# A change to a kernel

A Trainium2 kernel in raw Bass. Each change is traced through the code before it is run; then its result is given, and at the end why.

## The inputs

From the reference program:

~~~python
kernel_name = 'mk_conv_preact_d4_conv_nchw1024_r4_d56de8'
~~~

The reference program's inputs, by name, type and shape:

~~~text
x: float32 [8, 256, 16, 16]
L0_conv_conv_w: float32 [256, 281]
L0_conv_conv_b: float32 [256]
L1_conv_w_qkv: float32 [24, 8]
L1_conv_b_qkv: float32 [24]
L2_conv_W: float32 [256, 256]
L2_conv_gamma: float32 [1]
L3_conv_gate_w: float32 [8, 256]
L3_conv_w1: float32 [8, 256, 256]
L3_conv_w2: float32 [8, 256, 256]
L3_conv_w3: float32 [8, 256, 256]
~~~

## The kernel

This version passes the check below. Parts that the changes do not touch are left out, as marked.

~~~python
import concourse.bass as bass
from concourse import mybir
from contextlib import ExitStack
def conv_stack_kernel(nc, x, conv_wT, conv_cT, conv_b, qkv_blocks, qk_bias, v_bias, gram_wT, gamma,
                      gate_wT, w13T, w2T, identity, ones, group_ones, edge_mask, expert_rank,
                      before, tables,
                      out):
    fp32, bf16 = mybir.dt.float32, mybir.dt.bfloat16
    ALU, ACT, AX = mybir.AluOpType, mybir.ActivationFunctionType, mybir.AxisListType.X
    AXY = mybir.AxisListType.XY
    B, C, SIDE = x.shape[0], x.shape[1], x.shape[2]
    N = SIDE * SIDE
    P = 128
    H = C // P
    T = B * N
    TILES = T // P
    CH = 512
    NCH = T // CH
    BPC = CH // N
    GROUP = 8
    K = 5
# ... lines 22 to 25 left out
    HEADS, D = 32, C // 32
    PARTS = 3
    KR = PARTS * PARTS * D
    HPG = 4
# ... lines 30 to 38 left out
    E = gate_wT.shape[1]
    TOP = 2
    PAIRS = TOP * TILES
    SLOTS = (TOP * T + E * (P - 1)) // P
    YROWS = T + P
    YR = 4
# ... lines 45 to 47 left out
    gram_dram = nc.dram_tensor("gram_rows", (TILES, P, ROW), fp32, kind="Internal").ap()
    part_dram = nc.dram_tensor("qk_parts", (2, C, PARTS, T), bf16, kind="Internal").ap()
    row_dram = nc.dram_tensor("token_rows", (YROWS, C + E), fp32, kind="Internal").ap()
    y_dram = nc.dram_tensor("pair_rows", (TOP * T + SLOTS * P, C), fp32, kind="Internal").ap()
    ctx = ExitStack()
    with ctx:
        def sb(name, shape, dt=fp32):
            return ctx.enter_context(nc.sbuf_tensor(name, shape, dt))
        def sem(name):
            return ctx.enter_context(nc.semaphore(name))
        def view(t, off, dims, rows=P):
            width = 1
            for s in t.shape[1:]:
                width *= s
            return bass.AP(t, off, [[width, rows]] + [list(d) for d in dims])
        x_res = sb("x_res", [P, H, T])
        x_hat = sb("x_hat", [P, H, T])
        work = sb("work", [P, H * T])
        e_ring = sb("e_ring", [P, ER, UW])
        scratch = sb("scratch", [P, 6144])
        q_stack = sb("q_stack", [KR, HPG, T], bf16)
        k_stack = sb("k_stack", [KR, HPG, T], bf16)
        v_slot = sb("v_slot", [P, B * H, HPG, HPG * D])
        w13_sb = sb("w13_sb", [P, H, E * 2 * C])
        w2_sb = sb("w2_sb", [P, H, E * C])
        conv_wT_sb = sb("conv_wT_sb", [P, H, C])
# ... lines 74 to 80 stand in the diff
        gate_sb = sb("gate_sb", [P, H, E])
        ident = sb("ident", [P, P])
        ident_neg = sb("ident_neg", [P, P], bf16)
        ones_sb = sb("ones_sb", [P, P])
# ... lines 85 to 96 left out
        SPC = H * BPC
        stats = sb("stats", [P, NCH, SPC, 6])
        gn = sb("gn", [P, NCH, 4, SPC])
        gn_tmp = sb("gn_tmp", [P, NCH, SPC])
        m_bf = sb("m_bf", [P, 2, P], bf16)
        ps = ctx.enter_context(nc.psum_tensor("ps", [P, 8, CH], fp32))
        TPC = CH // P
# ... lines 104 to 115 left out
        rest = e_ring[:, 0:2, :].rearrange("p a (s c) -> p (a s) c", s=2)
# ... lines 117 to 131 left out
        y_back = [buf.rearrange("p (t c) -> p t c", t=TILES) for buf in (work[:, :], x_hat[:, :].rearrange("p h t -> p (h t)"))]
        COL = 11 * TILES * E
        POS, HI, LO = (COL + 128 + i * PAIRS for i in range(3))
# ... lines 135 to 139 left out
        GATE = EMPTY + SLOTS
        OWN_GATE = GATE + SLOTS
        AWAY = OWN_GATE + E
        HALF = TILES // 2
# ... lines 144 to 153 stand in the diff
        def bank(i):
            return ps[:, i, :]
        def s_view(off, *dims):
            return view(scratch, off, dims)
        x_in = [sem(f"x_in{c}") for c in range(NCH)]
        first_in, conv_in, consts_in, w_in = sem("first_in"), sem("conv_in"), sem("consts_in"), sem("w_in")
        pool_init = sem("pool_init")
        gn_sums = [sem(f"gn_sums{k}") for k in range(4)]
# ... lines 162 to 168 stand in the diff
        parts_out = [sem(f"parts_out{n}") for n in range(2 * H)]
        cor_done, cor_tr, cor_t_done, y_done, relu_done, x1_done = (
            sem(n) for n in ("cor_done", "cor_tr", "cor_t_done", "y_done", "relu_done", "x1_done"))
        qk_done, part1, rest_done, part2, part3 = (
            sem(n) for n in ("qk_done", "part1", "rest_done", "part2", "part3"))
        v_done, v_stored = sem("v_done"), sem("v_stored")
        stack_in = [sem(f"stack_in{i}") for i in range(HPG)]
        scores_done, max_done, sub_done, exp_done, sum_done, ln_done = (
            sem(n) for n in ("scores_done", "max_done", "sub_done", "exp_done", "sum_done", "ln_done"))
        r_done, norm_done, pv_done = (sem(n) for n in ("r_done", "norm_done", "pv_done"))
        v_slot_ready = [sem(f"v_slot_ready{i}") for i in range(HPG)]
        acc_out, acc_tr, x2_added = (sem(n) for n in ("acc_out", "acc_tr", "x2_added"))
        tr2_done, xt_done, cx_done, cx_out, xx_done, xx_out, o_done, x3_done, xsum_done = (
            sem(n) for n in ("tr2_done", "xt_done", "cx_done", "cx_out", "xx_done", "xx_out", "o_done", "x3_done",
                             "xsum_done"))
        logits_done, logits_read, shifted, gate_exp, comb_done, gate_own, gate_done = (
            sem(n) for n in ("logits_done", "logits_read", "shifted", "gate_exp", "comb_done", "gate_own", "gate_done"))
        h_done, gelu_done, gated_done, gtr_done, gt_done, ye_done, ye_out = (
            sem(n) for n in ("h_done", "gelu_done", "gated_done", "gtr_done", "gt_done", "ye_done", "ye_out"))
        rtr_done, row_done, row_out, zero_out = sem("rtr_done"), sem("row_done"), sem("row_out"), sem("zero_out")
# ... lines 189 to 192 left out
        y_out = [sem(f"y_out{i}") for i in range(YR)]
        y_sum = sem("y_sum")
        xtr_done, xt_out = sem("xtr_done"), sem("xt_out")
        y_in = [sem(f"y_in{b}") for b in range(B)]
# ... lines 197 to 213 left out
        def score_banks(v):
            return ps[:, 2 * (v % SLOT):2 * (v % SLOT) + 2, :]
        def quarter(q):
            return slice((q % 2) * TILES + (q // 2) * HALF, (q % 2) * TILES + (q // 2 + 1) * HALF)
        def later_than(U, k):
# ... lines 219 to 225 stand in the diff
                for h in range(H):
                    sp.dma_start(x_res[:, h, c * CH:(c + 1) * CH].rearrange("p (b n) -> p b n", b=BPC),
                                 x[c * BPC:(c + 1) * BPC, h * P:(h + 1) * P].rearrange("b p y x -> p b (y x)")
                                 ).then_inc(x_in[c], 16)
                if c == 0:
# ... lines 231 to 242 stand in the diff
            for c in range(NCH):
                sp.wait_ge(gram_row, TPC * (c + 1))
                sp.dma_start(gram_dram[c * TPC:(c + 1) * TPC].rearrange("t p r -> p t r"),
                             view(scratch, GST + (c % 2) * TPC * ROW, [[ROW, TPC], [1, ROW]])
                             ).then_inc(gram_out[c], 16)
                sp.wait_ge(gram_out[c], 16)
                skew = bass.AP(gram_dram.tensor, c * TPC * P * ROW, [[ROW + 1, P], [P * ROW, TPC], [1, WIN]])
                sp.dma_start(view(scratch, BAND + c * TPC * WIN, [[WIN, TPC], [1, WIN]]), skew
                             ).then_inc(band_in[c], 16)
# ... lines 252 to 277 stand in the diff
                sp.wait_ge(scores_done, 4 * (i + 1))
                load_stack(1, i)
            for g in range(1, NG - 1):
                for i in range(HPG):
                    sp.wait_ge(scores_done, g * UPG + 4 * (i + 1))
                    load_stack(g + 1, i)
                    sp.dma_start(*weights[(g - 1) * HPG + i]).then_inc(w_in, 16)
            assert (NG - 2) * HPG == len(weights)
            for c in range(NCH):
                sp.wait_ge(row_done, BPC * (c + 1))
                sp.dma_start(row_dram[c * CH:(c + 1) * CH, 0:C].rearrange("(t p) c -> p t c", p=P),
                             rows[:, c * TPC:(c + 1) * TPC]).then_inc(row_out, 16)
            sp.wait_ge(comb_done, 1)
            sp.dma_start(row_dram[0:T, C:C + E].rearrange("(t p) e -> p t e", p=P),
                         s_view(7 * TILES * E, [E, TILES], [1, E])).then_inc(row_out, 16)
# ... lines 293 to 302 stand in the diff
                             x_res[:, :, b * N:(b + 1) * N]).then_inc(out_done, 16)
            sp.wait_ge(out_done, 16 * B)
        @block.gpsimd
        def _(pool):
# ... lines 307 to 312 stand in the diff
                                        parts[s // 2][:, s % 2, 1, c * CH:(c + 1) * CH], ALU.subtract).then_inc(part3, 1)
            def weights(U, u):
                pool.wait_ge(r_done, U + 1)
# ... lines 316 to 321 left out
            for b in range(B):
                pool.wait_ge(xhat_act, B * 2 + b + 1)
                pool.wait_ge(xhat_dve, B * 2 + b + 1)
                nc.gpsimd.tensor_tensor(x_res[:, :, b * N:(b + 1) * N], x_res[:, :, b * N:(b + 1) * N],
                                        x_hat[:, :, b * N:(b + 1) * N], ALU.add).then_inc(xsum_done, 1)
            for q in range(4):
                pool.wait_ge(hi_hot, q + 1)
                js = quarter(q)
                nc.gpsimd.tensor_tensor(hot_hi[:, 0, js], hot_hi[:, 2, js], view(tab, TILE0 + js.start, [[1, HALF], [0, SLOTS]]),
                                        ALU.mult).then_inc(hi_tiled, 1)
# ... lines 332 to 353 left out
        def _(act):
# ... lines 355 to 364 left out
            def deviation(k, c, n=1):
                act.wait_ge(gn_var, gn_calls(k, c))
                power(gn[:, c:c + n, 2], gn[:, c:c + n, 1], gn_rstd)
            def normalise(k, c):
                act.wait_ge(gn_coef, gn_calls(k, c))
                for i in range(BPC):
                    cols = slice((c * BPC + i) * N, (c * BPC + i + 1) * N)
                    nc.scalar.activation(x_hat[:, 0, cols], x_res[:, 0, cols], ACT.Identity,
                                         bias=gn[:, c, 3, i:i + 1], scale=gn[:, c, 2, i:i + 1]).then_inc(xhat_act, 1)
# ... lines 374 to 376 left out
            def squares_of(c):
                act.wait_ge(xhat_act, BPC * (c + 1))
                act.wait_ge(xhat_dve, BPC * (c + 1))
                nc.scalar.activation(view(work, c * CH, [[T, H], [1, CH]]), x_hat[:, :, c * CH:(c + 1) * CH],
                                     ACT.Square).then_inc(sq_done, 1)
            def inverse_norms(c):
                act.wait_ge(n2_floor, c + 1)
                power(rnorm[c], rnorm[c], rn_done)
            def conv_out(d):
                if d == 0:
                    act.wait_ge(conv_in, 16 * CONV)
                for o in range(H):
                    act.wait_ge(y_done, H * d + o + 1)
                    if d >= 1:
                        act.wait_ge(x1_done, d)
                    nc.scalar.activation(view(scratch, YB + o * CH, [[1, CH]]), bank(CONV_BANK[d % 2][o]), ACT.Relu,
                                         bias=conv_b_sb[:, o:o + 1]).then_inc(relu_done, 1)
            def first_part(n):
                s, c = QK_TILES[n]
                act.wait_ge(qk_done, n + 1)
# ... lines 397 to 403 stand in the diff
                nc.scalar.activation(parts[s // 2][:, s % 2, 1, c * CH:(c + 1) * CH], rest[:, n % 4], ACT.Copy).then_inc(part2, 1)
            def qk_tile(n):
                first_part(n)
                if n >= 1:
                    second_part(n - 1)
            deviation(0, 0)
            normalise(0, 0)
# ... lines 411 to 442 stand in the diff
            nc.scalar.activation(ones_bf[:], ones_sb[:], ACT.Copy).then_inc(act_chain, 1)
            chain[0] += 2
            def fill_v(g, i):
                nc.scalar.activation(view(v_slot, i * (HPG * D + D), [[HPG * HPG * D, B * H], [1, D]]),
                                     view(work, g * (HPG * D) + i * D, [[C, B * H], [1, D]]),
                                     ACT.Copy).then_inc(v_slot_ready[i], 1)
            def exponentials(U, v, u):
                act.wait_ge(sub_done, U + 1)
                if later_than(U, ER):
# ... lines 452 to 458 stand in the diff
                nc.scalar.activation(s_ln[:, u % 2], s_sum[:, u % 2], ACT.Ln).then_inc(ln_done, 1)
            def inverse(U, u):
                act.wait_ge(ln_done, U + 1)
# ... lines 462 to 464 left out
            def evacuate(g):
                act.wait_ge(pv_done, g * UPG)
                nc.scalar.activation(o_sb, bank(6), ACT.Copy).then_inc(acc_out, 1)
            def attention_step(U, v, u, g, has):
# ... lines 469 to 475 left out
                if u in (0, 1, 2, LAG) and has(u + 1) and has(0):
                    i = min(u, HPG - 1)
                    act.wait_ge(pv_done, g * UPG - 4 * (HPG - 1 - i))
# ... lines 479 to 522 left out
            def slot_step(s, r, body):
                if body(s):
# ... lines 525 to 527 left out
                    nc.scalar.activation(x_turned[:, r % 2], ps[:, 2 + r % 2, 0:C], ACT.Copy).then_inc(xt_out, 1)
                if body(s - 1):
# ... lines 530 to 532 left out
                    nc.scalar.activation(gelu1[:, (r + 1) % 2], ps[:, (r + 1) % 2, 0:C], ACT.Gelu).then_inc(gelu_done, 1)
                if body(s - 2):
                    act.wait_ge(gtr_done, s - 1)
                    if not isinstance(s, int) or s >= 4:
# ... lines 537 to 542 stand in the diff
            def count(ins):
                chain[0] += 1
                ins.then_inc(dve_chain, 1)
# ... lines 546 to 549 left out
            def statistics(k, c):
                for h in range(H):
                    for i in range(BPC):
                        b = c * BPC + i
                        count(nc.vector.bn_stats(stats[:, c, h * BPC + i], x_res[:, h, b * N:(b + 1) * N]))
                dve.wait_ge(dve_chain, chain[0])
                square, mean, scaled = (view(stats, c * SPC * 6 + i, [[6, SPC], [3, 2]]) for i in range(3))
                link(nc.vector.tensor_tensor(square, mean, mean, ALU.mult))
                nc.vector.scalar_tensor_tensor(out=square, in0=scaled, scalar=2.0 / N, in1=square, op0=ALU.mult,
                                               op1=ALU.add).then_inc(gn_sums[k], 1)
            def variance(k, c, n=1):
                dve.wait_ge(gn_group, gn_calls(k, c))
                pg = view(ps, GN_BANK[k] * CH, [[2 * SPC, n], [2, SPC], [1, 2]])
                mean, var, tmp = gn[:, c:c + n, 0], gn[:, c:c + n, 1], gn_tmp[:, 0:n]
                link(nc.vector.tensor_copy(mean, pg[:, :, :, 1]))
# ... lines 565 to 571 stand in the diff
                link(nc.vector.scalar_tensor_tensor(out=tmp, in0=rstd, scalar=-0.5, in1=rstd, op0=ALU.mult, op1=ALU.mult))
                link(nc.vector.tensor_tensor(tmp, tmp, var, ALU.mult))
                link(nc.vector.scalar_tensor_tensor(out=rstd, in0=tmp, scalar=1.5, in1=rstd, op0=ALU.add, op1=ALU.mult))
# ... lines 575 to 595 stand in the diff
                    q0 = (t // 2) * N + (P - REACH if hb else 0)
                    nc.vector.tensor_tensor(view(scratch, off, [[1, ROW - REACH]]), ps[:, 2 + i % 2, 0:ROW - REACH],
                                            rnorm[c][:, q0:q0 + ROW - REACH], ALU.mult).then_inc(gram_row, 1)
            def turned_correlations(d):
                dve.wait_ge(cor_tr, d + 1)
                nc.vector.tensor_tensor(cor_t[:, d * CH:(d + 1) * CH], ps[0:NK, 0, :], rnorm[d][0:NK], ALU.mult
                                        ).then_inc(cor_t_done, 1)
            def correlations(d):
                dve.wait_ge(band_in[d], 16)
                if d == 0:
                    dve.wait_ge(conv_in, 16 * CONV)
                nc.vector.tensor_tensor(view(scratch, COR + d * TPC * NK, [[NK, TPC], [K, K], [1, K]]),
                                        view(scratch, BAND + d * TPC * WIN, [[WIN, TPC], [1, K], [SIDE, K]]),
                                        view(mask_sb, 0, [[0, TPC], [1, K], [0, K]]), ALU.mult).then_inc(cor_done, 1)
            def add_conv(d):
                dve.wait_ge(relu_done, H * (d + 1))
                xr = x_res[:, :, d * CH:(d + 1) * CH]
                nc.vector.tensor_tensor(xr, xr, view(scratch, YB, [[CH, H], [1, CH]]), ALU.add).then_inc(x1_done, 1)
                dve.wait_ge(x1_done, d + 1)
            def qk_tile(n):
                s, c = QK_TILES[n]
                dve.wait_ge(part1, n + 1)
                if n == 3:
# ... lines 619 to 631 stand in the diff
            second_half(0, 0)
            for c in range(1, NCH):
                dve.wait_ge(x_in[c], 16 * H)
# ... lines 635 to 673 stand in the diff
            def maximum(U, v, u):
                dve.wait_ge(scores_done, U + 1)
                if later_than(U, 2):
# ... lines 677 to 679 left out
            def total(U, u):
# ... lines 681 to 683 left out
                nc.vector.tensor_reduce(s_sum[:, u % 2], by_position(e_ring[:, u % ER, :]), AXY, ALU.add).then_inc(sum_done, 1)
            def add_heads(g, group):
                dve.wait_ge(acc_tr, group)
                xr = view(x_res, g * (HPG * D) - HPG * D, [[T, H], [N, B], [1, HPG * D]])
                nc.vector.tensor_tensor(xr, xr, view(ps, 7 * CH, [[N, H], [HPG * D, B], [1, HPG * D]]),
                                        ALU.add).then_inc(x2_added, 1)
# ... lines 690 to 703 left out
            def choose(c, chunks, call, last=False):
                tiles = chunks * TPC
# ... lines 706 to 825 left out
            pos, hi = (s_view(o, [1, PAIRS]) for o in (POS, HI))
# ... lines 827 to 853 left out
            def slot_step(s, r, body):
# ... lines 855 to 869 left out
                if body(s - 3):
                    dve.wait_ge(ye_done, s - 2)
                    if not isinstance(s, int) or s >= 7:
                        dve.wait_ge(y_out[(r + 1) % YR], (s - r) * (16 // YR) + 16 * ((r - 3) // YR))
                    nc.vector.tensor_scalar(y_rows[:, (r + 1) % YR], ps[:, 6 + (r + 1) % 2, 0:C],
                                            view(scratch, (s - 3) + GATE, [[1, 1]]), None, ALU.mult).then_inc(ye_out, 1)
            slot_steps(dve, slot_step)
            for i in range(B + 1):
                if i < B:
                    dve.wait_ge(y_in[i], 16 * TOP)
                    nc.vector.tensor_tensor(y_back[0][:, H * i:H * (i + 1)], y_back[0][:, H * i:H * (i + 1)],
                                            y_back[1][:, H * i:H * (i + 1)], ALU.add).then_inc(y_sum, 1)
# ... lines 882 to 887 left out
        @block.tensor
        def _(pe):
            def group_norm(k, c, n=1):
# ... lines 891 to 898 stand in the diff
                last.then_inc(gn_group, 1)
            def normed(k, b):
                pe.wait_ge(xhat_act, B * k + b + 1)
# ... lines 902 to 915 stand in the diff
                    i, hb = c * TPC + t, t % 2
                    if i >= 2:
                        pe.wait_ge(gram_row, i - 1)
                    q0 = (i // 2) * N + (P - REACH if hb else 0)
                    for h in range(H):
                        last = nc.tensor.matmul(ps[:, 2 + i % 2, 0:ROW - REACH], x_hat[:, h, i * P:(i + 1) * P],
                                                x_hat[:, h, q0:q0 + ROW - REACH], start=(h == 0), stop=(h == H - 1))
                    last.then_inc(gram_done, 1)
            def conv_features(d, o):
                if d == 0:
                    pe.wait_ge(conv_in, 16 * CONV)
                normed(0, BPC * (d + 1) - 1)
                if d >= 2:
                    pe.wait_ge(relu_done, H * (d - 2) + o + 1)
                for h in range(H):
                    nc.tensor.matmul(bank(CONV_BANK[d % 2][o]), conv_wT_sb[:, h, o * P:(o + 1) * P],
# ... lines 932 to 937 stand in the diff
                    last = nc.tensor.transpose(ps[0:NK, 0, t * P:(t + 1) * P],
                                               view(scratch, COR + (d * TPC + t) * NK, [[1, NK]]), ident[:])
                last.then_inc(cor_tr, 1)
            def conv_correlations(d):
                pe.wait_ge(cor_t_done, d + 1)
                for o in range(H):
                    nc.tensor.matmul(bank(CONV_BANK[d % 2][o]), conv_cT_sb[:, o * P:(o + 1) * P], cor_t[:, d * CH:(d + 1) * CH],
                                     start=False, stop=True).then_inc(y_done, 1)
            def qk_tile(n):
                s, c = QK_TILES[n]
# ... lines 948 to 999 stand in the diff
                    last = nc.tensor.matmul(view(ps, 2 * (v % SLOT) * CH + (b // 2) * (2 * P) + b % 2, [[2, P]]),
                                            k_stack[:, i, b * N + mh * P:b * N + (mh + 1) * P],
                                            q_stack[:, i, b * N + nh * P:b * N + (nh + 1) * P],
# ... lines 1003 to 1011 left out
            def product(U, u, g):
                i, mh, nh = u // 4, (u // 2) % 2, u % 2
# ... lines 1014 to 1031 left out
            def attention_step(U, v, u, g, has):
# ... lines 1033 to 1035 left out
                    subtract(U - 1, v - 1, (u - 1) % UPG)
                if has(LAG):
                    product(U - LAG, (u - LAG) % UPG, g)
# ... lines 1039 to 1044 stand in the diff
            group_norm(2, 1)
            def logits(c):
                normed(3, BPC * (c + 1) - 1)
# ... lines 1048 to 1170 left out
            for b in range(B):
                pe.wait_ge(y_sum, b + 1)
                if b >= 2:
# ... lines 1174 to 1180 stand in the diff
            L3_conv_gate_w, L3_conv_w1, L3_conv_w2, L3_conv_w3):
    import numpy as np
    f = np.float32
    C, P, D, S, K = 256, 128, 8, 16, 5
    E = L3_conv_w1.shape[0]
# ... lines 1186 to 1196 left out
    TILES, T = 16, 2048
    SLOTS = (2 * T + E * (P - 1)) // P
# ... lines 1199 to 1201 left out
    return {
# ... lines 1203 to 1207 left out
        "qk_bias": np.stack([np.tile(b_qkv[:D], P // D), np.tile(b_qkv[D:2 * D], P // D)], 1),
# ... lines 1209 to 1238 left out
~~~

## The check

Each version is built for the chip and then run in the instruction-level simulator with its race detector on. The run must end, and the outputs must be finite and agree with the reference within bounds. A version can fail by a data race, a semaphore race, a deadlock, NaN or inf, wrong values, a read of memory that it has not written, or a refusal by the build. The simulator fills memory that was never written with NaN and refuses most reads of bytes that still belong to an earlier tile.

## Change 1, to the kernel above

~~~diff
--- before.py
+++ after.py
@@ -74,7 +74,8 @@
         conv_cT_sb = sb("conv_cT_sb", [NK, C])
         conv_b_sb = sb("conv_b_sb", [P, H])
         qkv_sb = sb("qkv_sb", [P, 3, P])
-        qk_bias_sb = sb("qk_bias_sb", [P, 2])
+        qk_bias_sb = sb("qk_bias_sb", [P, 3])
+        k_wT_sb = sb("k_wT_sb", [P, P])
         v_bias_sb = sb("v_bias_sb", [P, D])
         gram_wT_sb = sb("gram_wT_sb", [P, H, C])
         gamma_sb = sb("gamma_sb", [P, 1])
@@ -144,10 +145,13 @@
         RANK_BANK, ROW_BANK = 3, (5, 0)
         HUGE = 3.0e38
         v_all = work[:, :].rearrange("p (t c) -> p t c", t=TILES)
-        GN_BANK = (5, 5, 7, 7)
+        GN_BANK = (0, 5, 7, 7)
         QK_TILES = [(s, c) for half in range(H) for c in range(NCH) for s in (2 * half, 2 * half + 1)]
-        QK_BANK = [2 + n % 2 if n < 2 * NCH else n % 4 for n in range(2 * H * NCH)]
+        QK_BANK = [2 + n % 2 if n < 4 else n % 4 for n in range(2 * H * NCH)]
         NORM_BANK = 5
+        V_COUNT = (0, 1, 0, 1, 1, 1, 1, 1, 1, 1, 1, 1, 1, 1, 2, 2)
+        V_TILES = [range(sum(V_COUNT[:n]), sum(V_COUNT[:n + 1])) for n in range(2 * H * NCH)]
+        RH = P // D
         def gn_calls(k, c):
             return (1 if c == 0 else 2) if k == 0 else 2 + NCH * (k - 1) + c + 1
         CONV_BANK = ((6, 7), (1, 4))
@@ -162,7 +166,8 @@
         gn_group, gn_var, gn_rstd, gn_coef = (sem("gn_" + n) for n in ("group", "var", "rstd", "coef"))
         xhat_act, xhat_dve = sem("xhat_act"), sem("xhat_dve")
         dve_chain, act_chain = sem("dve_chain"), sem("act_chain")
-        sq_done, n2_done, n2_floor, rn_done, fn_done = (sem(n) for n in ("sq_done", "n2_done", "n2_floor", "rn_done", "fn_done"))
+        sq_done, sq_sum, n2_done, n2_floor, rn_done = (sem(n) for n in ("sq_done", "sq_sum", "n2_done", "n2_floor", "rn_done"))
+        k_turned = sem("k_turned")
         gram_done, gram_row = sem("gram_done"), sem("gram_row")
         gram_out = [sem(f"gram_out{c}") for c in range(NCH)]
         band_in = [sem(f"band_in{c}") for c in range(NCH)]
@@ -219,7 +224,7 @@
             return not isinstance(U, int) or U >= k
         assert (SLOTS - 7) % XR == 0 and UPG % ER == 0
         block = ctx.enter_context(nc.Block())
-        FIRST, CONV, LATER = 3, 4, 9
+        FIRST, CONV, LATER = 3, 4, 10
         @block.sync
         def _(sp):
             for c in range(NCH):
@@ -231,12 +236,12 @@
                     for dst, src in ((conv_wT_sb[:], conv_wT.rearrange("h p o -> p h o")), (mask_sb[:], edge_mask),
                                      (conv_cT_sb[:], conv_cT), (conv_b_sb[:], conv_b)):
                         sp.dma_start(dst, src).then_inc(conv_in, 16)
-            later = ((qkv_sb[:], qkv_blocks.rearrange("s p o -> p s o")), (qk_bias_sb[:], qk_bias), (v_bias_sb[:], v_bias),
+            later = ((qkv_sb[:], qkv_blocks.rearrange("s p o -> p s o")), (qk_bias_sb[:, 0:2], qk_bias), (qk_bias_sb[:, 2:3], bass.AP(qk_bias.tensor, 1, [[2, D], [2 * D, RH], [1, 1]])), (v_bias_sb[:], v_bias),
                      (gram_wT_sb[:], gram_wT.rearrange("h p o -> p h o")), (gamma_sb[:], gamma),
                      (gate_sb[:], gate_wT.rearrange("(h p) e -> p h e", p=P)), (rank_sb[:], expert_rank),
                      (before_sb[:], before), (tab[:], tables))
             for dst, src in later:
-                sp.dma_start(dst, src).then_inc(consts_in, 16)
+                sp.dma_start(dst, src, allow_slow_non_contiguous=True).then_inc(consts_in, 16)
             sp.wait_ge(pool_init, 2)
             zeros = v_slot[:, :].rearrange("p a h d -> p (a h d)")
             sp.dma_start(row_dram[T:YROWS], zeros[:, 0:C + E]).then_inc(zero_out, 16)
@@ -252,26 +257,26 @@
             weights = ([(w13_sb[:, h, n * 2 * C:(n + 1) * 2 * C], w13T[h, :, n * 2 * C:(n + 1) * 2 * C]) for n in range(E) for h in range(H)]
                        + [(w2_sb[:, f, n * 2 * C:(n + 1) * 2 * C], w2T[f, :, n * 2 * C:(n + 1) * 2 * C]) for n in range(E // 2) for f in range(2)])
             def load_stack(g, i):
-                row = (g * HPG + i) * D * PARTS * T
-                sp.dma_start(q_stack[:, i, :], bass.AP(part_dram.tensor, row, [[0, PARTS], [T, D * PARTS], [1, T]])
+                head = g * HPG + i
+                half, r = head // RH, head % RH
+                sp.dma_start(q_stack[:, i, :], bass.AP(part_dram.tensor, head * D * PARTS * T, [[0, PARTS], [T, D * PARTS], [1, T]])
                              ).then_inc(stack_in[i], 16)
-                for a in range(PARTS):
-                    k_src = bass.AP(part_dram.tensor, row + C * PARTS * T + a * T, [[PARTS * T, D], [0, PARTS], [1, T]])
-                    sp.dma_start(k_stack[a * PARTS * D:(a + 1) * PARTS * D, i, :], k_src).then_inc(stack_in[i], 16)
-            def store_parts(h, s, lo, hi, n):
-                sp.wait_ge(part3, n)
-                sp.dma_start(bass.AP(part_dram.tensor, (s * C + h * P) * PARTS * T + lo, [[PARTS * T, P], [T, PARTS], [1, hi - lo]]),
+                sp.dma_start(k_stack[:, i, :], bass.AP(part_dram.tensor, (C + half * P) * PARTS * T + r * T,
+                                                       [[RH * T, PARTS * D], [0, PARTS], [1, T]])).then_inc(stack_in[i], 16)
+            def store_parts(h, s, lo, hi):
+                row, part = ((PARTS * T, T), (T, P * T))[s]
+                sp.dma_start(bass.AP(part_dram.tensor, (s * C + h * P) * PARTS * T + lo, [[row, P], [part, PARTS], [1, hi - lo]]),
                              parts[h][:, s, :, lo:hi]).then_inc(parts_out[2 * h + s], 16)
-            for s in range(2):
-                store_parts(0, s, 0, T - CH, 2 * NCH - 3 + s)
-            for s in range(2):
-                store_parts(0, s, T - CH, T, 2 * NCH - 1 + s)
+            for n in range(2 * NCH):
+                sp.wait_ge(part3, n + 1)
+                store_parts(0, n % 2, n // 2 * CH, (n // 2 + 1) * CH)
             for n in range(2):
-                sp.wait_ge(parts_out[n], 32)
+                sp.wait_ge(parts_out[n], 16 * NCH)
             for i in range(HPG):
                 load_stack(0, i)
             for s in range(2):
-                store_parts(1, s, 0, T, 4 * NCH - 1 + s)
+                sp.wait_ge(part3, 4 * NCH - 1 + s)
+                store_parts(1, s, 0, T)
             for n in range(2, 4):
                 sp.wait_ge(parts_out[n], 16)
             for i in range(HPG):
@@ -293,10 +298,8 @@
             for i in range(YR):
                 sp.wait_ge(y_out[i], 16 * ((SLOTS - i + YR - 1) // YR))
             for b in range(B):
-                for k in range(TOP):
-                    sp.dma_start(y_back[k][:, H * b:H * (b + 1)],
-                                 y_dram[k * T + b * N:k * T + (b + 1) * N].rearrange("(t p) c -> p t c", p=P)
-                                 ).then_inc(y_in[b], 16)
+                sp.dma_start(y_back[0][:, H * b:H * (b + 1)], y_dram[b * N:(b + 1) * N].rearrange("(p t) c -> p t c", p=P)
+                             ).then_inc(y_in[b], 16)
             for b in range(B):
                 sp.wait_ge(x4_done, b + 1)
                 sp.dma_start(out[b].rearrange("(h p) y x -> p h (y x)", p=P),
@@ -307,6 +310,10 @@
             nc.gpsimd.memset(view(scratch, GST, [[1, 2 * TPC * ROW]]), 0.0).then_inc(pool_init, 1)
             nc.gpsimd.memset(v_slot[:], 0.0).then_inc(pool_init, 1)
             pool.wait_ge(pool_init, 2)
+            for c in range(NCH):
+                pool.wait_ge(sq_done, c + 1)
+                sq = [work[:, h * T + c * CH:h * T + (c + 1) * CH] for h in range(H)]
+                nc.gpsimd.tensor_tensor(sq[0], sq[0], sq[1], ALU.add).then_inc(sq_sum, 1)
             for n, (s, c) in enumerate(QK_TILES):
                 pool.wait_ge(part2, n + 1)
                 nc.gpsimd.tensor_tensor(parts[s // 2][:, s % 2, 2, c * CH:(c + 1) * CH], rest[:, n % 4],
@@ -397,7 +404,7 @@
                 if n == 2 * NCH:
                     act.wait_ge(x1_done, NCH)
                 nc.scalar.activation(parts[s // 2][:, s % 2, 0, c * CH:(c + 1) * CH], bank(QK_BANK[n]), ACT.Identity,
-                                     bias=qk_bias_sb[:, s % 2:s % 2 + 1]).then_inc(part1, 1)
+                                     bias=qk_bias_sb[:, 2 * (s % 2):2 * (s % 2) + 1]).then_inc(part1, 1)
             def second_part(n):
                 s, c = QK_TILES[n]
                 act.wait_ge(rest_done, n + 1)
@@ -411,32 +418,30 @@
             squares_of(0)
             inverse_norms(0)
             deviation(0, 1, NCH - 1)
-            for c in (1, 2):
+            for c in range(1, NCH):
                 normalise(0, c)
                 squares_of(c)
-            inverse_norms(1)
-            normalise(0, 3)
-            squares_of(3)
+            for c in range(1, NCH):
+                inverse_norms(c)
+            act.wait_ge(consts_in, 16 * LATER)
+            nc.scalar.activation(k_wT_sb[:].rearrange("p (d r) -> p d r", d=D), view(qkv_sb, P, [[1, D], [D, RH]]), ACT.Copy
+                                 ).then_inc(k_turned, 1)
             conv_out(0)
-            inverse_norms(2)
             conv_out(1)
-            inverse_norms(3)
             deviation(1, 0)
             normalise(1, 0)
             conv_out(2)
-            act.wait_ge(consts_in, 16 * LATER)
             deviation(1, 1)
+            normalise(1, 1)
             qk_tile(0)
-            normalise(1, 1)
-            qk_tile(1)
             conv_out(3)
             deviation(1, 2)
             normalise(1, 2)
+            qk_tile(1)
+            deviation(1, 3)
             qk_tile(2)
-            qk_tile(3)
-            deviation(1, 3)
             normalise(1, 3)
-            for n in range(4, 2 * H * NCH):
+            for n in range(3, 2 * H * NCH):
                 qk_tile(n)
             second_part(2 * H * NCH - 1)
             nc.scalar.activation(before_bf[:], before_sb[:], ACT.Copy).then_inc(act_chain, 1)
@@ -452,7 +457,7 @@
                     act.wait_ge(pv_done, U - ER + 1)
                 elif U == 2:
                     for s in range(2):
-                        act.wait_ge(parts_out[s], 32)
+                        act.wait_ge(parts_out[s], 16 * NCH)
                 nc.scalar.activation(e_ring[:, u % ER, :], score_banks(v), ACT.Exp).then_inc(exp_done, 1)
             def logarithm(U, u):
                 act.wait_ge(sum_done, U + 1)
@@ -537,6 +542,11 @@
                         act.wait_ge(ye_done, s - 3)
                     nc.scalar.activation(gated_t[:, r % 2], ps[:, 4 + r % 2, 0:C], ACT.Copy).then_inc(gt_done, 1)
             slot_steps(act, slot_step)
+            for i in range(YR):
+                act.wait_ge(y_out[i], 16 * ((SLOTS - i + YR - 1) // YR))
+            for b in range(B):
+                act.dma_start(y_back[1][:, H * b:H * (b + 1)], y_dram[T + b * N:T + (b + 1) * N].rearrange("(p t) c -> p t c", p=P)
+                              ).then_inc(y_in[b], 16)
         @block.vector
         def _(dve):
             chain = [0]
@@ -565,7 +575,7 @@
                 link(nc.vector.tensor_tensor(tmp, mean, mean, ALU.mult))
                 link(nc.vector.tensor_tensor(var, pg[:, :, :, 0], tmp, ALU.subtract))
                 nc.vector.tensor_scalar(var, var, 0.0, EPS, ALU.max, ALU.add).then_inc(gn_var, 1)
-            def second_half(k, c, n=1):
+            def coefficients(k, c, n=1):
                 dve.wait_ge(gn_rstd, gn_calls(k, c))
                 mean, var, rstd = (gn[:, c:c + n, i] for i in range(3))
                 tmp = gn_tmp[:, 0:n]
@@ -575,21 +585,24 @@
                 nc.vector.scalar_tensor_tensor(out=gn[:, c:c + n, 3], in0=mean, scalar=-1.0, in1=rstd, op0=ALU.mult,
                                                op1=ALU.mult).then_inc(gn_coef, 1)
                 dve.wait_ge(gn_coef, gn_calls(k, c))
-                for j in range(c, c + n):
-                    for i in range(BPC):
-                        cols = slice((j * BPC + i) * N, (j * BPC + i + 1) * N)
-                        nc.vector.tensor_scalar(x_hat[:, 1, cols], x_res[:, 1, cols], gn[:, j, 2, BPC + i:BPC + i + 1],
-                                                gn[:, j, 3, BPC + i:BPC + i + 1], ALU.mult, ALU.add).then_inc(xhat_dve, 1)
+            def normalised_half(c):
+                for i in range(BPC):
+                    cols = slice((c * BPC + i) * N, (c * BPC + i + 1) * N)
+                    nc.vector.tensor_scalar(x_hat[:, 1, cols], x_res[:, 1, cols], gn[:, c, 2, BPC + i:BPC + i + 1],
+                                            gn[:, c, 3, BPC + i:BPC + i + 1], ALU.mult, ALU.add).then_inc(xhat_dve, 1)
+            def second_half(k, c):
+                coefficients(k, c)
+                normalised_half(c)
             def floor_of_norms(c):
                 dve.wait_ge(n2_done, c + 1)
                 nc.vector.tensor_scalar(rnorm[c], bank(NORM_BANK), EPS_NORM2, None, ALU.max).then_inc(n2_floor, 1)
-            def gram_rows(c):
+            def gram_rows(c, tiles=range(TPC)):
                 dve.wait_ge(rn_done, c + 1)
                 if c == 0:
                     dve.wait_ge(pool_init, 1)
                 if c >= 2:
                     dve.wait_ge(gram_out[c - 2], 16)
-                for t in range(TPC):
+                for t in tiles:
                     i, hb = c * TPC + t, t % 2
                     dve.wait_ge(gram_done, i + 1)
                     off = GST + (c % 2) * TPC * ROW + t * ROW + (0 if hb else REACH)
@@ -619,13 +632,14 @@
                     dve.wait_ge(y_done, H * NCH)
                 if n >= 4:
                     dve.wait_ge(part3, n - 3)
-                nc.vector.scalar_tensor_tensor(out=rest[:, n % 4], in0=bank(QK_BANK[n]), scalar=qk_bias_sb[:, s % 2:s % 2 + 1],
+                nc.vector.scalar_tensor_tensor(out=rest[:, n % 4], in0=bank(QK_BANK[n]), scalar=qk_bias_sb[:, 2 * (s % 2):2 * (s % 2) + 1],
                                                in1=parts[s // 2][:, s % 2, 0, c * CH:(c + 1) * CH], op0=ALU.add,
                                                op1=ALU.subtract).then_inc(rest_done, 1)
-                dve.wait_ge(v_done, n + 1)
-                nc.vector.tensor_tensor(v_all[:, n].rearrange("p (r d) -> p r d", d=D),
-                                        ps[:, 6 + n % 2, 0:C].rearrange("p (r d) -> p r d", d=D),
-                                        view(v_bias_sb, 0, [[0, HEADS], [1, D]]), ALU.add).then_inc(v_stored, 1)
+                for m in V_TILES[n]:
+                    dve.wait_ge(v_done, m + 1)
+                    nc.vector.tensor_tensor(v_all[:, m].rearrange("p (r d) -> p r d", d=D),
+                                            ps[:, 6 + m % 2, 0:C].rearrange("p (r d) -> p r d", d=D),
+                                            view(v_bias_sb, 0, [[0, HEADS], [1, D]]), ALU.add).then_inc(v_stored, 1)
             dve.wait_ge(x_in[0], 16 * H)
             statistics(0, 0)
             variance(0, 0)
@@ -635,39 +649,47 @@
                 statistics(0, c)
             floor_of_norms(0)
             variance(0, 1, NCH - 1)
-            gram_rows(0)
-            second_half(0, 1, NCH - 1)
-            for t in range(1, NCH):
-                floor_of_norms(t)
-                correlations(t - 1)
-                if t >= 2:
-                    add_conv(t - 2)
-                if t >= 3:
-                    variance(1, t - 3)
-                gram_rows(t)
-                if t >= 3:
-                    second_half(1, t - 3)
-                turned_correlations(t - 1)
-                if t >= 2:
-                    statistics(1, t - 2)
-            dve.wait_ge(consts_in, 16 * LATER)
-            add_conv(2)
+            gram_rows(0, range(2))
+            coefficients(0, 1, NCH - 1)
+            normalised_half(1)
+            gram_rows(0, range(2, TPC))
+            normalised_half(2)
+            normalised_half(3)
+            floor_of_norms(1)
+            correlations(0)
+            floor_of_norms(2)
+            gram_rows(1)
+            turned_correlations(0)
+            floor_of_norms(3)
+            gram_rows(2)
+            correlations(1)
+            add_conv(0)
+            gram_rows(3)
+            turned_correlations(1)
+            statistics(1, 0)
+            correlations(2)
+            variance(1, 0)
+            add_conv(1)
+            second_half(1, 0)
+            statistics(1, 1)
+            turned_correlations(2)
             correlations(3)
             variance(1, 1)
             turned_correlations(3)
+            add_conv(2)
             second_half(1, 1)
             statistics(1, 2)
+            dve.wait_ge(consts_in, 16 * LATER)
             qk_tile(0)
+            add_conv(3)
+            variance(1, 2)
+            statistics(1, 3)
+            second_half(1, 2)
             qk_tile(1)
-            variance(1, 2)
-            add_conv(3)
-            second_half(1, 2)
-            statistics(1, 3)
+            variance(1, 3)
             qk_tile(2)
-            qk_tile(3)
-            variance(1, 3)
             second_half(1, 3)
-            for n in range(4, 2 * H * NCH):
+            for n in range(3, 2 * H * NCH):
                 qk_tile(n)
             def by_position(ap):
                 return ap.rearrange("p (q n k) -> p n q k", q=BQ, k=2)
@@ -891,8 +913,8 @@
                 pe.wait_ge(gn_sums[k], c + n)
                 if (k, c) != (0, 0):
                     pe.wait_ge(gn_var, gn_calls(k, c) - 1)
-                if k < 2 and (k, c) != (0, 0):
-                    pe.wait_ge(n2_floor, 1 if k == 0 else NCH)
+                if k == 1:
+                    pe.wait_ge(n2_floor, NCH)
                 for i in range(2):
                     last = nc.tensor.matmul(view(ps, GN_BANK[k] * CH, [[2 * SPC, n], [2, SPC], [1, 2]]), group_sb[:],
                                             stats[:, c:c + n, :, 3 * i:3 * i + 2], start=(i == 0), stop=(i == 1))
@@ -902,14 +924,11 @@
                 pe.wait_ge(xhat_dve, B * k + b + 1)
             pe.wait_ge(first_in, 16 * FIRST)
             def norms(c):
-                pe.wait_ge(sq_done, c + 1)
-                pe.wait_ge(gn_var, 1 if c == 0 else 2)
+                pe.wait_ge(sq_sum, c + 1)
                 if c >= 1:
                     pe.wait_ge(n2_floor, c)
-                for h in range(H):
-                    last = nc.tensor.matmul(bank(NORM_BANK), ones_sb[:], work[:, h * T + c * CH:h * T + (c + 1) * CH],
-                                            start=(h == 0), stop=(h == H - 1))
-                last.then_inc(n2_done, 1)
+                nc.tensor.matmul(bank(NORM_BANK), ones_sb[:], work[:, c * CH:(c + 1) * CH], start=True, stop=True
+                                 ).then_inc(n2_done, 1)
             def gram(c):
                 normed(0, BPC * (c + 1) - 1)
                 for t in range(TPC):
@@ -932,6 +951,7 @@
                                      x_hat[:, h, d * CH:(d + 1) * CH], start=(h == 0), stop=False)
             def turn_correlations(d):
                 pe.wait_ge(cor_done, d + 1)
+                pe.wait_ge(gn_var, 2)
                 if d >= 1:
                     pe.wait_ge(cor_t_done, d)
                 for t in range(TPC):
@@ -948,52 +968,66 @@
                 h = s // 2
                 if n == 0:
                     pe.wait_ge(consts_in, 16 * LATER)
+                    pe.wait_ge(k_turned, 1)
                     pe.wait_ge(gram_row, TILES)
-                    pe.wait_ge(relu_done, H * (NCH - 1))
                 normed(1, BPC * (c + 1) - 1)
-                if n == 2 * NCH:
+                if n == 4:
                     pe.wait_ge(relu_done, H * NCH)
                 if n >= 2:
-                    pe.wait_ge(rest_done, n - 1 if n < 2 * NCH else n - 3)
-                nc.tensor.matmul(bank(QK_BANK[n]), qkv_sb[:, s % 2], x_hat[:, h, c * CH:(c + 1) * CH],
+                    pe.wait_ge(rest_done, n - 1 if n < 4 else n - 3)
+                nc.tensor.matmul(bank(QK_BANK[n]), k_wT_sb[:] if s % 2 else qkv_sb[:, 0], x_hat[:, h, c * CH:(c + 1) * CH],
                                  start=True, stop=True).then_inc(qk_done, 1)
-                normed(1, n // 2)
-                if n >= 2:
-                    pe.wait_ge(v_stored, n - 1)
-                for h in range(H):
-                    last = nc.tensor.matmul(ps[:, 6 + n % 2, h * P:(h + 1) * P], x_hat[:, h, n * P:(n + 1) * P],
-                                            qkv_sb[:, 2], start=True, stop=True)
-                last.then_inc(v_done, 1)
+                for m in V_TILES[n]:
+                    normed(1, m // 2)
+                    if m == 0:
+                        pe.wait_ge(relu_done, H * (NCH - 1))
+                    if m >= 2:
+                        pe.wait_ge(v_stored, m - 1)
+                    for h in range(H):
+                        last = nc.tensor.matmul(ps[:, 6 + m % 2, h * P:(h + 1) * P], x_hat[:, h, m * P:(m + 1) * P],
+                                                qkv_sb[:, 2], start=True, stop=True)
+                    last.then_inc(v_done, 1)
+            def keep_busy(b, n):
+                for _ in range(n):
+                    nc.tensor.matmul(bank(b), ones_sb[:], view(ones_sb, 0, [[0, TPC], [1, P]]), start=True, stop=True)
             group_norm(0, 0)
             conv_features(0, 0)
             norms(0)
             group_norm(0, 1, NCH - 1)
             gram(0)
             conv_features(0, 1)
-            for t in range(1, NCH):
-                norms(t)
-                conv_features(t, 0)
-                if t >= 3:
-                    group_norm(1, t - 3)
-                gram(t)
-                turn_correlations(t - 1)
-                conv_features(t, 1)
-                conv_correlations(t - 1)
+            conv_features(1, 0)
+            norms(1)
+            conv_features(1, 1)
+            norms(2)
+            gram(1)
+            turn_correlations(0)
+            norms(3)
+            gram(2)
+            conv_correlations(0)
+            gram(3)
+            conv_features(2, 0)
+            turn_correlations(1)
+            conv_features(2, 1)
+            conv_correlations(1)
+            group_norm(1, 0)
+            conv_features(3, 0)
+            turn_correlations(2)
+            conv_features(3, 1)
+            conv_correlations(2)
+            turn_correlations(3)
             group_norm(1, 1)
             qk_tile(0)
-            turn_correlations(3)
-            qk_tile(1)
             conv_correlations(3)
             group_norm(1, 2)
-            qk_tile(2)
-            qk_tile(3)
+            qk_tile(1)
             group_norm(1, 3)
-            for n in range(4, 2 * H * NCH):
+            for n in range(2, 2 * H * NCH):
                 qk_tile(n)
             def scores(U, v, u, g):
                 i, mh, nh = u // 4, (u // 2) % 2, u % 2
                 if u % 4 == 0:
-                    pe.wait_ge(stack_in[i], (g + 1) * ((PARTS + 1) * 16))
+                    pe.wait_ge(stack_in[i], (g + 1) * 32)
                 if later_than(U, SLOT):
                     pe.wait_ge(exp_done, U - SLOT + 1)
                 for b in range(B):
@@ -1039,6 +1073,7 @@
                 if u == LAG + 1 and has(LAG + 2):
                     transpose_heads(g)
             pe.wait_ge(rest_done, 2 * H * NCH)
+            keep_busy(0, 3)
             attention_steps(pe, attention_step)
             transpose_heads(NG)
             group_norm(2, 0)
@@ -1174,7 +1209,7 @@
                     pe.wait_ge(x4_done, b - 1)
                 for h in range(H):
                     for nh in range(2):
-                        last = nc.tensor.transpose(ps[:, b % 2, h * N + nh * P:h * N + (nh + 1) * P],
+                        last = nc.tensor.transpose(view(ps, (b % 2) * CH + h * N + nh, [[2, P]]),
                                                    y_back[0][:, 2 * b + nh, h * P:(h + 1) * P], ident[:])
                 last.then_inc(ytr_done, 1)
 def _arrays(x, L0_conv_conv_w, L0_conv_conv_b, L1_conv_w_qkv, L1_conv_b_qkv, L2_conv_W, L2_conv_gamma,
~~~

### Trace

1. The diff, hunk by hunk, without judgement.
- SBUF: `qk_bias_sb` grows to 3 columns; `k_wT_sb` [128,128] is new.
- Constants: `GN_BANK[0]` 5→0; `QK_BANK` alternates 2,3 for n<4; `V_COUNT`, `V_TILES`, `RH`=16 are new.
- Semaphores: `sq_sum`, `k_turned` in, `fn_done` out; `LATER` 10.
- SP: a third bias DMA; k parts stored and loaded in a new DRAM order; stores per chunk; pair rows as `(p t)`, only k=0.
- Pool: sums the two halves of the squares in `work`.
- ACT: reordered; builds `k_wT_sb`; `parts_out` waits 64; issues the k=1 pair-row DMA.
- DVE: `second_half` split, `gram_rows` split, reordered, V loop.
- PE: one-matmul norms, moved waits, reordered, `keep_busy`, `stack_in` target 32, transposes into stride 2.

2. Sizes: T=2048, N=256, B=8, H=2, CH=512, NCH=4, BPC=2, TPC=4, TILES=16, D=8, KR=72. `V_COUNT` sums 0+1+0+1+10+4 = 16 over 16 entries. `later` lists qkv, two biases, v_bias, gram_wT, gamma, gate, rank, before, tab: 10, matching `LATER`.

3. Does the k layout still pair with q? `k_wT_sb` column (d,r) copies block-1 column `d + 8r`, so output partition d*16+r holds head r, dim d. The store puts part a at a*128*T + (d*16+r)*T. The load starts at r*T and steps 16*T for 24 values j, so j = 8a+d, repeated 3 times: row 24a+3d+rep. The old per-a loads gave the same row. q rows remain 24a+3d+part. Bias element (d,r) reads 1+2d+16r, that is row d+8r column 1, onto partition d*16+r. `2 * (s % 2)` picks column 0 or 2. Values agree.

4. Store counts. For n<8 `QK_TILES[n]` is (n%2, n//2), the same as the SP loop, and `part3` n+1 covers it. `parts_out[0..1]` get four DMAs: 64 = 16*NCH, used by SP and by the exponential at U==2. Half 1 waits 15 and 16 and still posts 16 each. `stack_in[i]` receives two DMAs per group, 32(g+1), always a full count.

5. Norms. ACT writes both squares, Pool waits `sq_done` c+1, adds SBUF to SBUF in place and increments `sq_sum`; PE waits that. Later V writes into `work` by DVE follow `n2_done` 4, which follows PE, which follows Pool. No overlap is left unordered.

6. Bank 0 now holds group norm 0, then turned correlations, then QK n=4. `turn_correlations` waits `gn_var` 2, after both DVE reads. QK n=4 waits `relu_done` 8, which needs conv_correlations(3), hence `cor_t_done` 4: the DVE read of bank 0 is finished. Bank 1 (odd conv) is freed by the same wait. Reuse: n=2 needs `rest_done` 1 (n=0, bank 2), n=6 needs 3 (n=2), n=8 needs 5 (n=4, bank 0), n=15 needs 12 (n=11, bank 3). Bank 5: group norm 1 waits `n2_floor` 4, and norms wait `n2_floor` c.

7. V banks 6, 7: the `relu_done` 6 wait moved to m==0, at n=1, before any write there; d=2 is the last conv user. m=2 needs `v_stored` 1. At n=14, m=12 needs 11 (m=10, stored at n=12) and m=13 needs 12 (n=13). At n=15, m=15 needs 14, stored by DVE in tile 14. No cycle.

8. Does the new order deadlock early? DVE `gram_rows(0, range(2))` needs `gram_done` 2, and PE gram i=2 needs `gram_row` 1: progress. ACT `squares_of(3)` needs `xhat_dve` 8, given before `floor_of_norms(1)`. PE norms(2) needs `n2_floor` 2; DVE `correlations(0)` between needs only band 0 from SP. PE turn(0) needs `cor_done` 1; DVE then reaches floor(3) after turned(0), while PE norms(3) needs floor(2), not floor(3).

9. Later half. conv_features(2,0) needs `relu_done` 1, given. conv_correlations(1) needs turned(1), after `gram_rows(3)`. group_norm(1,0) needs statistics(1,0), then DVE variance(1,0). ACT deviation(1,0) follows conv_out(1), which needs x1_done 1. PE turn(3) needs correlations(3), placed before variance(1,1). DVE add_conv(2) needs conv_out(2), which needs conv_correlations(2), earlier on PE. QK 0 needs xhat counts 10, given by second_half(1,0). conv_correlations(3), conv_out(3), add_conv(3), variance(1,2) follow. ACT QK 1 then DVE QK 1 then variance(1,3), deviation(1,3), ACT QK 2, DVE QK 2, second_half(1,3). PE QK 2 needs only xhat 12 and `rest_done` 1. It runs to the end.

10. Overwrites of `x_hat` by normalisation 1: chunk 2 is read by conv_features(2), before group_norm(1,0); chunk 3 by conv_features(3), before group_norm(1,1). The Trainium skill states matmuls complete in program order, so `gn_group` covers the gram reads as well. `gn_coef` carries that to ACT.

11. `rest` lies on `e_ring` slots 0 and 1; other aliases are in left-out lines. DVE QK 0 still follows turned(3) and the `n == 3` wait on `y_done` remains, so the printed ordering is no weaker. The first ACT write of `parts[0]` still follows conv_out(2), now also `gn_coef` 4.

12. Pair rows. Token 2p+t sits at partition p, tile 2b+t, for both k. The transpose writes offset h*N + nh + 2p, restoring token order. It is fp32, so the skill's pairing hazard for 1- and 2-byte transposes does not apply. `y_in[b]` needs 32 from two DMAs, full count. ACT waits the same `y_out` totals as SP did, and the `x_hat` readers lie upstream of the y rows.

13. `keep_busy(0, 3)`: bank 0 was last read for QK 12; PE waits `rest_done` 16, and rest itself waited `part1`. `ones_sb` was loaded under `first_in`. The moving view has 4×128 = 512 columns into 512. Its 3-D operand against a 2-D output, and the `allow_slow_non_contiguous` argument, rest on the builder; the DMAs already mix such shapes. Scores overwrite bank 0 afterwards on the same queue. The 516 added bytes cannot be totalled from the printed lines.

14. Weighing: no fault was found. The riskiest new access is QK n=4 into bank 0, closed by `pe.wait_ge(relu_done, H * NCH)`; the remaining doubt is hidden aliasing and the builder. The forecast is a pass.

Verdict before the run: it passes the check (chance of passing: 80 in 100).

### Result

The version passed the check. It also gave the right result on a Trainium2 chip.

## Why change 1 passed

A near version deadlocked:

~~~text
DeadlockException: Deadlock detected!
simulate(): machine quiescent with 28 timeline(s) still parked — deadlock:
  core 0 I-2484: parked on SemWait { wait: SyncWait { sync_type: semaphore, id: 145, ant_name: Some("relu_done"), wait_mode: sem_ge_imm, wait_value: Some(4), wait_reg: None }, receive_overhead_ns: 7 }
  core 0 I-285: parked on SemWait { wait: SyncWait { sync_type: semaphore, id: 150, ant_name: Some("part2"), wait_mode: sem_ge_imm, wait_value: Some(1), wait_reg: None }, receive_overhead_ns: 35 }
[cut]
~~~

From that version to this one:

~~~diff
--- before.py
+++ after.py
@@ -428,10 +428,10 @@
                                  ).then_inc(k_turned, 1)
             conv_out(0)
+            conv_out(1)
             deviation(1, 0)
             normalise(1, 0)
-            conv_out(1)
+            conv_out(2)
             deviation(1, 1)
             normalise(1, 1)
-            conv_out(2)
             qk_tile(0)
             conv_out(3)
~~~

The riskiest place is the crossing of the ACT and DVE queues in the second normalisation. DVE issues `variance(1, 0)`, `add_conv(1)`, then `second_half(1, 0)`. `add_conv(1)` waits `relu_done` for `H * (d + 1)` = 4, which only ACT's `conv_out(1)` supplies. ACT's `normalise(1, 0)` waits `gn_coef` 3, which only `second_half(1, 0)` supplies. So `conv_out(1)` must stand before `normalise(1, 0)` on ACT; here it stands before `deviation(1, 0)`.

The near version put it after `normalise(1, 0)`. ACT then waited for DVE and DVE for ACT. The message shows `relu_done` parked at 4. The lines shown do not name the engine; by the printed code it is DVE's `add_conv(1)`, since PE, whose only wait for 4 is in `conv_features(3, 1)`, stops earlier at 3 in `conv_features(3, 0)`. Pool's `part2` wait for 1 is likely a consequence: no QK tile began.

The diff also moves `conv_out(2)`, which removes a second cycle: `add_conv(2)` waits 6 and precedes `second_half(1, 1)`, while the near `conv_out(2)` followed `normalise(1, 1)`.

The deciding rule comes from the code: each queue issues in order, so its wait order must be consistent with the other's. This version passed on a chip; no chip run of the near one is shown.

The trace in hindsight. The forecast was right. Step 9 decided it: "ACT deviation(1,0) follows conv_out(1)" is the order that matters, but it never says that `add_conv(1)` precedes `second_half(1, 0)` on DVE; nor does it set `conv_out(2)` against `normalise(1, 1)`. Step 8 is false in "needs only band 0 from SP": `correlations(0)` also waits `conv_in` for `16 * CONV` = 64. Step 9's "given by second_half(1,0)" covers only `xhat_dve` 10; `xhat_act` 10 comes from ACT's `normalise(1, 0)`. Steps 11 and 12 rested partly on left-out lines, the aliases and the later `x_hat` readers; step 13 on the builder. The result settles the doubts on space, the 3-D moving view and `allow_slow_non_contiguous`.

To carry over. When instructions are reordered on two engines that wait on each other, write both queues side by side and check, for each wait, that the increment it needs does not stand behind a wait on a later instruction of the first queue.
